# Moving the LSTM cell value that ScalarE reads into PSUM, with a separate SBUF copy for the next step

A Trainium2 kernel in raw Bass, reviewed for correctness before it was run.

## The reference

~~~python
import numpy as np
import jax
import jax.numpy as jnp
def _softmax(x, axis=-1):
    return jax.nn.softmax(x, axis=axis)
def _gelu(x):
    return jax.nn.gelu(x, approximate=True)
def _silu(x):
    return jax.nn.silu(x)
def _sigmoid(x):
    return jax.nn.sigmoid(x)
def _layernorm(x, axis=-1, eps=1e-05):
    m = jnp.mean(x, axis=axis, keepdims=True)
    v = jnp.var(x, axis=axis, keepdims=True)
    return (x - m) / jnp.sqrt(v + eps)
def _scatter_add(tgt, idx, src, axis=0):
    return tgt.at[idx].add(src)
def _segment_sum(src, seg, n):
    return jax.ops.segment_sum(src, seg, n)
kernel_name = 'mk_cond_resid_d4_seqx_r2_8e0f27'
def setup_inputs(seed: int=0):
    np.random.seed(seed)
    _w = jnp.asarray
    def _rec_inputs():
        import jax
        import jax.numpy as jnp
        _rk = jax.random.key(seed)
        x = -7.109e-05 + 0.9999 * jax.random.normal(jax.random.fold_in(_rk, 1), (4, 1024, 512), jnp.float32)
        _lenS = 1024 - jax.random.randint(jax.random.fold_in(_rk, 7), (4,), 0, max(1, 1024 // 4) + 1, jnp.int32)
        _lenS2 = 1024 - jax.random.randint(jax.random.fold_in(_rk, 8), (4,), 0, max(1, 1024 // 4) + 1, jnp.int32)
        cond_1024 = 0.00191187 + 0.999416 * jax.random.normal(jax.random.fold_in(_rk, 11), (4, 512), jnp.float32)
        return (x, cond_1024)
    x, cond_1024 = _rec_inputs()
    def _L0_cond_setup():
        import jax, jax.numpy as jnp
        import numpy as np
        N, T, D, H = (128, 128, 512, 512)
        key = jax.random.key(seed)
        k1, k2, k3, k4 = jax.random.split(key, 4)
        x = jax.random.normal(k1, (N, T, D), dtype=jnp.float32)
        h0 = jax.random.normal(k2, (N, H), dtype=jnp.float32)
        Wx = jax.random.normal(k3, (D, H), dtype=jnp.float32) / jnp.sqrt(jnp.float32(D))
        Wh = jax.random.normal(k4, (H, H), dtype=jnp.float32) / jnp.sqrt(jnp.float32(H))
        b = jnp.zeros((H,), dtype=jnp.float32)
        return {'x': x, 'h0': h0, 'Wx': Wx, 'Wh': Wh, 'b': b}
    _L0_cond_all = _L0_cond_setup()
    _L0_cond_in = {k: v for k, v in _L0_cond_all.items() if k in ('Wx', 'Wh', 'b')}
    del _L0_cond_all
    def _L1_cond_setup():
        import jax, jax.numpy as jnp
        import numpy as np
        key = jax.random.key(seed)
        ks = jax.random.split(key, 8)
        B, L, D, N, K = (4, 2048, 512, 64, 4)
        return {'x': jax.random.normal(ks[0], (B, L, D), dtype=jnp.float32), 'conv_w': jax.random.normal(ks[1], (K, 1, D), dtype=jnp.float32) * 0.1, 'conv_b': jnp.zeros((D,), dtype=jnp.float32), 'Wp': jax.random.normal(ks[2], (D, 2 * N), dtype=jnp.float32) * (1.0 / np.sqrt(D)), 'bp': jnp.zeros((2 * N,), dtype=jnp.float32), 'Ws': jax.random.normal(ks[3], (D, N), dtype=jnp.float32) * (1.0 / np.sqrt(D)), 'bs': jnp.zeros((N,), dtype=jnp.float32), 'A_log': jax.random.normal(ks[4], (N,), dtype=jnp.float32) * 0.02, 'dt_log': jax.random.normal(ks[5], (N,), dtype=jnp.float32) * 0.02, 'Wo': jax.random.normal(ks[6], (N, D), dtype=jnp.float32) * (1.0 / np.sqrt(N)), 'bo': jnp.zeros((D,), dtype=jnp.float32)}
    _L1_cond_all = _L1_cond_setup()
    _L1_cond_in = {k: v for k, v in _L1_cond_all.items() if k in ('conv_b', 'Wp', 'bp', 'Ws', 'bs', 'A_log', 'dt_log', 'Wo', 'bo')}
    del _L1_cond_all
    def _L2_cond_setup():
        import jax, jax.numpy as jnp
        import numpy as np
        N, T, D, H = (64, 256, 512, 512)
        key = jax.random.key(seed)
        k1, k2, k3, k4 = jax.random.split(key, 4)
        x = jax.random.normal(k1, (N, T, D), dtype=jnp.float32)
        h0 = jax.random.normal(k2, (N, H), dtype=jnp.float32)
        Wx = jax.random.normal(k3, (D, 4 * H), dtype=jnp.float32) / np.sqrt(D)
        Wh = jax.random.normal(k4, (H, 4 * H), dtype=jnp.float32) / np.sqrt(H)
        b = jnp.zeros((4 * H,), dtype=jnp.float32)
        return {'x': x, 'h0': h0, 'Wx': Wx, 'Wh': Wh, 'b': b}
    _L2_cond_all = _L2_cond_setup()
    _L2_cond_in = {k: v for k, v in _L2_cond_all.items() if k in ('Wx', 'Wh', 'b')}
    del _L2_cond_all
    def _L3_cond_setup():
        import jax, jax.numpy as jnp
        import numpy as np
        B, T, D = (128, 32, 512)
        ADA, INTER, RANK = (512, 512, 8)
        LN_EPS = 1e-05
        def _layernorm(x, g, b):
            mu = jnp.mean(x, axis=-1, keepdims=True)
            var = jnp.var(x, axis=-1, keepdims=True)
            return (x - mu) * jax.lax.rsqrt(var + LN_EPS) * g + b
        key = jax.random.key(seed)
        ks = jax.random.split(key, 9)
        return {'x': jax.random.normal(ks[0], (B, T, D), dtype=jnp.float32), 'ada_emb': jax.random.normal(ks[1], (B, ADA), dtype=jnp.float32), 'base_layer': jax.random.normal(ks[2], (D, D), dtype=jnp.float32), 'w1': jax.random.normal(ks[3], (ADA, INTER), dtype=jnp.float32) * 0.02, 'b1': jnp.zeros((INTER,), dtype=jnp.float32), 'w2': jax.random.normal(ks[4], (INTER, 2 * D * RANK), dtype=jnp.float32) * 0.02, 'b2': jnp.zeros((2 * D * RANK,), dtype=jnp.float32), 'ln_g': jnp.ones((ADA,), dtype=jnp.float32), 'ln_b': jnp.zeros((ADA,), dtype=jnp.float32)}
    _L3_cond_all = _L3_cond_setup()
    _L3_cond_in = {k: v for k, v in _L3_cond_all.items() if k in ('base_layer', 'w1', 'b1', 'w2', 'b2', 'ln_g', 'ln_b')}
    del _L3_cond_all
    return {'x': x, 'cond_1024': cond_1024, 'L0_cond_Wx': _L0_cond_in['Wx'], 'L0_cond_Wh': _L0_cond_in['Wh'], 'L0_cond_b': _L0_cond_in['b'], 'L1_cond_conv_b': _L1_cond_in['conv_b'], 'L1_cond_Wp': _L1_cond_in['Wp'], 'L1_cond_bp': _L1_cond_in['bp'], 'L1_cond_Ws': _L1_cond_in['Ws'], 'L1_cond_bs': _L1_cond_in['bs'], 'L1_cond_A_log': _L1_cond_in['A_log'], 'L1_cond_dt_log': _L1_cond_in['dt_log'], 'L1_cond_Wo': _L1_cond_in['Wo'], 'L1_cond_bo': _L1_cond_in['bo'], 'L2_cond_Wx': _L2_cond_in['Wx'], 'L2_cond_Wh': _L2_cond_in['Wh'], 'L2_cond_b': _L2_cond_in['b'], 'L3_cond_base_layer': _L3_cond_in['base_layer'], 'L3_cond_w1': _L3_cond_in['w1'], 'L3_cond_b1': _L3_cond_in['b1'], 'L3_cond_w2': _L3_cond_in['w2'], 'L3_cond_b2': _L3_cond_in['b2'], 'L3_cond_ln_g': _L3_cond_in['ln_g'], 'L3_cond_ln_b': _L3_cond_in['ln_b']}
def reference(x, cond_1024, L0_cond_Wx, L0_cond_Wh, L0_cond_b, L1_cond_conv_b, L1_cond_Wp, L1_cond_bp, L1_cond_Ws, L1_cond_bs, L1_cond_A_log, L1_cond_dt_log, L1_cond_Wo, L1_cond_bo, L2_cond_Wx, L2_cond_Wh, L2_cond_b, L3_cond_base_layer, L3_cond_w1, L3_cond_b1, L3_cond_w2, L3_cond_b2, L3_cond_ln_g, L3_cond_ln_b):
    import jax
    import jax.numpy as jnp
    def _L0_cond_ref(x, h0, Wx, Wh, b):
        import jax, jax.numpy as jnp
        import numpy as np
        N, T, D, H = (128, 128, 512, 512)
        xW = jnp.einsum('ntd,dh->nth', x, Wx) + b
        def step(prev_h, xw_t):
            next_h = jnp.tanh(xw_t + prev_h @ Wh)
            return (next_h, next_h)
        _, hs = jax.lax.scan(step, h0, jnp.swapaxes(xW, 0, 1))
        return jnp.swapaxes(hs, 0, 1)
    def _L1_cond_ref(x, conv_w, conv_b, Wp, bp, Ws, bs, A_log, dt_log, Wo, bo):
        import jax, jax.numpy as jnp
        import numpy as np
        B, L, D = x.shape
        K = conv_w.shape[0]
        N = Ws.shape[1]
        x_pad = jnp.pad(x, ((0, 0), (K - 1, 0), (0, 0)))
        conv = conv_b + sum((x_pad[:, k:k + L, :] * conv_w[k, 0] for k in range(K)))
        proj = conv @ Wp + bp
        B_t = jax.nn.softplus(proj[..., :N])
        C_t = jnp.tanh(proj[..., N:])
        u = x @ Ws + bs
        A = -jax.nn.softplus(A_log)
        dt = jax.nn.softplus(dt_log)
        decay = 1.0 + dt * A
        def step(state, inputs):
            u_t, b_t, c_t = inputs
            state = decay * state + dt * b_t * u_t
            return (state, c_t * state)
        init = jnp.zeros((B, N), dtype=x.dtype)
        xs = tuple((jnp.swapaxes(a, 0, 1) for a in (u, B_t, C_t)))
        _, ys = jax.lax.scan(step, init, xs, unroll=4)
        y = jnp.swapaxes(ys, 0, 1)
        return y @ Wo + bo
    def _L2_cond_ref(x, h0, Wx, Wh, b):
        import jax, jax.numpy as jnp
        import numpy as np
        N, T, D, H = (64, 256, 512, 512)
        Hdim = h0.shape[1]
        xW = jnp.einsum('ntd,dg->ntg', x, Wx) + b
        c0 = jnp.zeros_like(h0)
        def step(carry, xw_t):
            prev_h, prev_c = carry
            A = xw_t + prev_h @ Wh
            i = jax.nn.sigmoid(A[:, 0:Hdim])
            f = jax.nn.sigmoid(A[:, Hdim:2 * Hdim])
            o = jax.nn.sigmoid(A[:, 2 * Hdim:3 * Hdim])
            g = jnp.tanh(A[:, 3 * Hdim:4 * Hdim])
            next_c = f * prev_c + i * g
            next_h = o * jnp.tanh(next_c)
            return ((next_h, next_c), next_h)
        _, hs = jax.lax.scan(step, (h0, c0), jnp.swapaxes(xW, 0, 1))
        return jnp.swapaxes(hs, 0, 1)
    def _L3_cond_ref(x, ada_emb, base_layer, w1, b1, w2, b2, ln_g, ln_b):
        import jax, jax.numpy as jnp
        import numpy as np
        B, T, D = (128, 32, 512)
        ADA, INTER, RANK = (512, 512, 8)
        LN_EPS = 1e-05
        def _layernorm(x, g, b):
            mu = jnp.mean(x, axis=-1, keepdims=True)
            var = jnp.var(x, axis=-1, keepdims=True)
            return (x - mu) * jax.lax.rsqrt(var + LN_EPS) * g + b
        b, t, d = x.shape
        ae = _layernorm(ada_emb, ln_g, ln_b)
        h = jax.nn.gelu(ae @ w1 + b1, approximate=False)
        xw = h @ w2 + b2
        x_a, x_b = jnp.split(xw, 2, axis=-1)
        x_a = x_a.reshape(b, d, RANK)
        x_b = x_b.reshape(b, d, RANK)
        layer = base_layer[None, :, :] + jnp.einsum('bdr,bkr->bdk', x_a, x_b)
        out = jnp.einsum('btc,bco->bto', x, layer)
        return x + out
    x = x + _L0_cond_ref(x, cond_1024, L0_cond_Wx, L0_cond_Wh, L0_cond_b)
    x = x + _L1_cond_ref(x, cond_1024[:, None, :], L1_cond_conv_b, L1_cond_Wp, L1_cond_bp, L1_cond_Ws, L1_cond_bs, L1_cond_A_log, L1_cond_dt_log, L1_cond_Wo, L1_cond_bo)
    x = x + _L2_cond_ref(x, cond_1024, L2_cond_Wx, L2_cond_Wh, L2_cond_b)
    x = x + _L3_cond_ref(x, cond_1024, L3_cond_base_layer, L3_cond_w1, L3_cond_b1, L3_cond_w2, L3_cond_b2, L3_cond_ln_g, L3_cond_ln_b)
    return x
_drawn_inputs = setup_inputs
def setup_inputs(seed=0):
    import zlib
    import numpy as np
    out = dict(_drawn_inputs(seed))
    spreads = {'L0_cond_b': (0.0, 0.1),
     'L1_cond_conv_b': (0.0, 0.1),
     'L1_cond_bp': (0.0, 0.1),
     'L1_cond_bs': (0.0, 0.1),
     'L1_cond_bo': (0.0, 0.1),
     'L2_cond_b': (0.0, 0.551),
     'L3_cond_b1': (0.0, 0.513),
     'L3_cond_b2': (0.0, 0.1),
     'L3_cond_ln_g': (1.0, 0.6),
     'L3_cond_ln_b': (0.0, 0.8)}
    factors = {'L1_cond_A_log': 7.019, 'L1_cond_dt_log': 4.992}
    for name, (base, spread) in spreads.items():
        noise = np.random.default_rng([zlib.crc32(name.encode()), seed]).standard_normal(out[name].shape)
        drawn = base * np.exp(spread * noise) if base else spread * noise
        out[name] = jnp.asarray(drawn.astype(out[name].dtype))
    for name, factor in factors.items():
        out[name] = (out[name] * factor).astype(out[name].dtype)
    return out
~~~

## The kernel before

This version passed the check below.

Parts that the change does not touch are left out, as marked.

~~~python
import numpy as np
import concourse.bass as bass
from concourse import mybir
from contextlib import ExitStack
F32 = mybir.dt.float32
F16 = mybir.dt.float16
U32 = mybir.dt.uint32
ALU = mybir.AluOpType
ACT = mybir.ActivationFunctionType
AX = mybir.AxisListType
RMAX = bass.bass_isa.ReduceOp.max
P = 128
NB, T, D = 4, 1024, 512
CT = 32
NCH = T // CT
TOK = NB * CT
KB = D // P
QC = 32
NQ = P // QC
G = 4
GB = G * KB
NS = 64
TAPS = 4
RANK = 8
LN_EPS = 1e-5
H_SCALE = 4096.0
R_SCALE = 8192.0
NH = 2
HB = KB // NH
HG = G * HB
HW = HG * QC
RW = KB * QC
LO = 16
XS = 2 * LO
PIECES = [(a, a + 4) for a in range(0, CT, 4)]
# ... lines 36 to 38 left out
WQ = W2C // NQ
DP = WQ // RANK
W2BUFS = 3
VROWS = 56
XT_STEP = 4
HALO_STEP = 14
OUT_STEPS = [5, 11, 28, 29]
OUT_FREE_STEP = 8
SSM_MMS = [("u", TAPS - 1, b) for b in range(KB)] + [(c, k, b) for c in "BC" for k in range(TAPS) for b in range(KB)]
SSM_CUTS = [0, 9, 18, 27, 36]
EXP_STEP = 2
SERIES_STEP = 3
CT_STEP = 5
L0_STEPS = [6, 7, 8, 10]
X1_STEP = 6
WO_STEP = 9
X2_STEP = 10
HOLD_STEPS = [30, 31]
HS = CT * NB // 2
HT = HS // 2
LOG1P = (1.9999999998028126, 0.66666679307440023, 0.39998690902876916, 0.28620722106320493, 0.21393250697162652, 0.24413067815745709)
ARRIVE_STEP = 20
L2_STEP = 12
W1_STEP = 1
GELU_STEP = 2
W2_STEPS = [5 + -(-5 * q // 4) for q in range(W2N)]
LMAX_STEP = 5
LMAX_W = 1024
LMAX_N = KB * G * D // LMAX_W
LSCALE_STEP = LMAX_STEP + LMAX_N
LSPLIT_STEP = LSCALE_STEP + 3
H0_STEPS = [LSPLIT_STEP + G * (k + 1) for k in range(KB)]
WPK_STEP = 3
CB_STEP = 9
SSM_PREP_STEP = CT - 1
LAYER_STEP = CT
FIRST_HOLD = 6
# ... lines 76 to 78 left out
FIRST_FULL, LAST_FULL = 4, NCH - 3
assert (LAST_FULL + 1 - FIRST_FULL) % 2 == 0
HEAD = list(range(0, FIRST_FULL))
TAIL = list(range(LAST_FULL + 1, NCH + 3))
def resid_stack_kernel(nc, x, cond, l0_Wx, l0_Wh, l0_b, conv_b, Wp, bp, Ws, bs, A_log, dt_log, Wo, bo,
                       l2_Wx, l2_Wh, l2_b, base, w1, b1, w2, b2, ln_g, ln_b, out):
    ctx = ExitStack()
    with ctx:
        def sb(name, shape, dt=F32):
            return ctx.enter_context(nc.sbuf_tensor(name, shape, dt))
        def pb(name):
            return ctx.enter_context(nc.psum_tensor(name, [P, 512], F32))
        def sem(name):
            return ctx.enter_context(nc.semaphore(name))
        stage = sb("stage", [P, 3 * 2048])
        def reuse(at):
            return stage[:, at * KB * TOK:(at + 1) * KB * TOK]
        whl = sb("lstm_Wh_parts", [P, KB, NH, 2, NQ, HW], F16)
        whr = sb("rnn_Wh_parts", [P, KB, 2, NQ, RW], F16)
        wxl = sb("lstm_Wx", [P, KB, G * D])
        wxr = sb("rnn_Wx", [P, KB, D])
# ... lines 100 to 115 left out
        xscale_r = sb("rnn_in_scale", [P, 1])
        b_lsc = sb("b_lstm_scaled", [P, NH, G, HB])
        spt = sb("softplus_A_dt", [P, 2])
        decay = sb("decay", [P, CT])
# ... lines 120 to 131 left out
        HALO = TAPS - 1
# ... lines 133 to 146 left out
        tr = [[sb(f"lstm_sums_{h}{e}", [P, HG, XS + NB]) for e in range(2)] for h in range(NH)]
        gate = [sb(f"lstm_gates_2c{h}", [P, G + 1, HB * NB]) for h in range(NH)]
        cell = [t[:, G, :] for t in gate]
        prod = [sb(f"lstm_ig_fc{h}", [P, 2, HB * NB]) for h in range(NH)]
        o_s = [sb(f"lstm_o_scaled{h}", [P, HB * NB]) for h in range(NH)]
        tc = [sb(f"lstm_tanh_c{h}", [P, HB * NB]) for h in range(NH)]
        zabs, zmax, ez, den, rden, sr, qr, bt, ct, drive, pol_a, pol_b, st_ = [
            stage[:, 3 * 512 + HS * q:3 * 512 + HS * (q + 1)] for q in range(13)]
        wpk = stage[:, 6 * 512:10 * 512].rearrange("p (k b c) -> p k b c", k=TAPS, b=KB)
        wo2 = stage[:, 10 * 512:11 * 512]
        y = stage[:, 11 * 512:11 * 512 + TOK].rearrange("p (t n) -> p t n", n=NB)
        states = st_.rearrange("p (t n) -> p t n", n=2)
        st0 = sb("state0", [P, 2])
        spw = sb("softplus_work", [P, 9, 2])
        whl32 = wxl
        xl_flat = [t[:, :, :, :].rearrange("p t g n -> p (t g n)") for t in xl]
        w1s = xl_flat[1].rearrange("p (k n) -> p k n", k=KB)
        w2s = [layer[:, q, :, :].rearrange("p k d -> p (k d)") for q in range(W2BUFS)]
        whr32 = layer[:, W2BUFS - 1, :, :]
        xw = xl_flat[0].rearrange("p (e r a d) -> p e r a d", e=2, r=RANK, d=DP)
        xab = sb("x_a", [RANK, NB, D])
        xbb = xl_flat[1][0:RANK, :].rearrange("p (n d) -> p n d", n=NB)
        baseI = layer[:, NB - 1, :, :]
        crow, lnc, lnq = [t[0:NB, :, :, :].rearrange("p b t n -> p (b t n)") for t in (x2, x2s[0], x3s[0])]
        stat = sb("ln_stat", [NB, 8])
        aeT = sb("aeT", [P, KB, QC])
        hmT = sb("hmT", [P, KB, QC])
        hm_arg = sb("hm_arg", [P, KB, QC])
        psL0, psL1, psR, psOut, psX, psS, psA, psB = [pb(n) for n in
            ("ps_lstm0", "ps_lstm1", "ps_rnn", "ps_out", "ps_x", "ps_ssm", "ps_lstm_in_a", "ps_lstm_in_b")]
        psL = (psL0, psL1)
        arg_r = psR[:, RW:RW + KB * NB].rearrange("p (g n) -> p g n", n=NB)
        arg = [psL0[:, HW + h * HG * NB:HW + (h + 1) * HG * NB].rearrange("p (g n) -> p g n", n=NB) for h in range(NH)]
        psI = (psA, psB)
        d_rnnw, d_rnnx, d_x0, d_rows, d_crow, d_lstmw, d_w1, d_wx, d_ssm, d_xab, d_base, d_b2 = [sem(n) for n in
            ("d_rnnw", "d_rnnx", "d_x0", "d_rows", "d_crow", "d_lstmw", "d_w1", "d_wx", "d_ssm", "d_xab", "d_base", "d_b2")]
        d_w2 = [sem(f"d_w2_{q}") for q in range(W2BUFS)]
        q_id, q_vec, q_cleared = [sem(n) for n in ("q_id", "vec_chain", "cleared")]
        (rows_mm, x0_mm, x0_t, xr0_mm, rmax, rmax_all, r_scaled, r_hi, r_split, rnn_h0_mm, ln_var, ln_std, ln_rows, ln_mm, ln_t,
         w1_mm, hm_t, hm_ready, w2_mm, xw_ready, lmax_s, lmax_all, l_scaled, l_src, l_hi, l_split, lstm_h0_mm, ab_exp,
         ssm_consts, layer_mm, layer_ready, wpk_ready, cb_mm, cb_ready, lmax_row, lmax_top) = [sem(n) for n in (
            "rows_mm", "x0_mm", "x0_ready", "xr0_mm", "rnn_max", "rnn_max_all", "rnn_scaled", "rnn_hi", "rnn_split", "rnn_h0_mm",
            "ln_var", "ln_std", "ln_rows", "ln_mm", "ln_ready", "w1_mm", "hm_arg_ready", "hm_ready", "w2_mm", "xw_ready", "lstm_max",
            "lstm_max_all", "lstm_scaled", "lstm_src", "lstm_hi", "lstm_split", "lstm_h0_mm", "ab_exp", "ssm_consts",
            "layer_mm", "layer_ready", "wpk_ready", "cb_mm", "cb_ready", "lstm_max_row", "lstm_max_top")]
        arrive = sem("engines_arrived")
        x_arrived = sem("x_arrived")
        go = {e: sem(f"go_{e}") for e in ("pe", "act", "vec", "pool")}
        names = [f"{n}{h}" for h in range(NH) for n in ("lstm_mm", "lstm_summed", "lstm_gated", "lstm_cell", "lstm_tanhc",
                                                        "lstm_h_ready", "lstm_in_ready")]
        names += ["rnn_mm", "rnn_x_filled", "rnn_summed", "rnn_tanh", "rnn_h_ready", "vec_done", "pool_done", "act_done",
                  "xT_mm", "xT_ready", "l0_mm", "l0_ready", "b_mm", "c_mm", "exp_ready", "ct_ready", "y_ready", "wo_mm",
                  "x2_ready", "l2_mm", "l2_ready", "out_mm", "out_ready", "out_stored", "x1_ready", "x3_ready", "next_x_arrived"]
        sets = [{n: sem(f"{n}_{e}") for n in names} for e in range(2)]
        set_range = []
        for e in range(2):
            nums = sorted(s.num for s in sets[e].values())
            assert nums == list(range(nums[0], nums[0] + len(nums)))
            set_range.append(range(nums[0], nums[-1] + 1))
        block = ctx.enter_context(nc.Block())
        def rows(w):
            return w.rearrange("(k p) n -> p k n", p=P)
# ... lines 209 to 276 left out
        def _(pool):
# ... lines 278 to 286 left out
            def body(_i, par, known, w, p):
# ... lines 288 to 293 left out
                Q = nc.gpsimd
# ... lines 295 to 355 left out
        def _(act):
# ... lines 357 to 376 left out
            act.dma_start(xrow[:, :], x.rearrange("n (i t) d -> i n t d", t=CT)[1]).then_inc(x_arrived, 16)
            nc.scalar.activation(stat[:, 6:7], stat[:, 2:3], ACT.Tanh).then_inc(ln_std, 1)
            act.wait_ge(r_scaled, 1)
            for k in range(KB):
                nc.scalar.activation(whr[:, k, 0, :, :].rearrange("p j (b c) -> p j b c", b=KB),
                                     whr32[:, k, :].rearrange("p (b j c) -> p j b c", b=KB, c=QC),
                                     ACT.Identity, scale=wscale[:, 0:1]).then_inc(r_hi, 1)
            act.wait_ge(r_scaled, 2)
            for m in range(KB):
                act.wait_ge(xr0_mm, m // 2 + 1)
                nc.scalar.activation(xr[0][:, m, :, :], (psA, psB)[m // 2][:, TOK * m:TOK * (m + 1)].rearrange("p (t n) -> p t n", n=NB),
                                     ACT.Identity, bias=b_rsc[:, m:m + 1], scale=xscale_r[:, :]).then_inc(x0_t, 1)
            gate_scale = act.alloc_register("gate_scale")
            rnn_scale = act.alloc_register("rnn_scale")
            act.reg_load(rnn_scale, unscale[0:1, 0:1].bitcast(U32))
            A = nc.scalar
            def body(_i, par, known, w, p):
                S, S_last = sets[par], sets[1 - par]
                def hidden_layer():
                    act.wait_ge(hm_t, 1)
                    for m in range(KB):
                        A.activation(hmT[:, m, 0:NB], hm_arg[:, m, 0:NB], ACT.Gelu, bias=b1T[:, m:m + 1]).then_inc(hm_ready, 1)
                def low_rank_rows(g):
                    act.wait_ge(w2_mm, KB * (g + 1))
                    A.activation(xw[:, g // (W2G // 2), :, g % (W2G // 2), :],
                                 (psB, psOut)[g % 2][:, 0:WQ].rearrange("p (d r) -> p r d", r=RANK), ACT.Copy).then_inc(xw_ready, 1)
                def lstm_weights(u):
                    k, g = u // G, u % G
                    src = whl32[:, k, g * D:(g + 1) * D]
                    if u == 0:
                        act.wait_ge(l_scaled, 1)
                    A.activation(src, src, ACT.Identity, scale=lgate[:, g // (G - 1):g // (G - 1) + 1]).then_inc(l_src, 1)
                    act.wait_ge(l_src, u + 1)
                    for h in range(NH):
                        A.activation(whl[:, k, h, 0, :, g * HB * QC:(g + 1) * HB * QC].rearrange("p j (b c) -> p j b c", b=HB),
                                     src.rearrange("p (h b j c) -> p h j b c", h=NH, b=HB, j=NQ)[:, h], ACT.Copy).then_inc(l_hi, 1)
                def gates(h, s):
                    act.wait_ge(S[f"lstm_summed{h}"], s + 1)
                    A.activation(gate[h][:, 0:G, :].rearrange("p g q -> p (g q)"), psL0[:, HW + h * HG * NB:HW + (h + 1) * HG * NB],
                                 ACT.Tanh, scale=gate_scale).then_inc(S[f"lstm_gated{h}"], 1)
                def out_gate(h, s):
                    act.wait_ge(S[f"lstm_gated{h}"], s + 1)
                    A.activation(o_s[h][:, :], gate[h][:, 2, :], ACT.Copy, scale=H_SCALE, bias=H_SCALE)
                def tanh_cell(h, s):
                    act.wait_ge(S[f"lstm_cell{h}"], s + 1)
                    A.activation(tc[h][:, :], cell[h], ACT.Tanh, scale=0.5).then_inc(S[f"lstm_tanhc{h}"], 1)
                for s in range(CT):
                    if w["lstm"]:
                        gates(0, s)
                        out_gate(0, s)
                        gates(1, s)
                        tanh_cell(0, s)
                        out_gate(1, s)
                        tanh_cell(1, s)
                    if s == 0 and p["rnn"]:
                        act.wait_ge(S_last["x1_ready"], len(PIECES))
                    if w["rnn"]:
                        act.wait_ge(S["rnn_summed"], s + 1)
                        A.activation(hr[:, :, s, :], arg_r, ACT.Tanh, scale=rnn_scale).then_inc(S["rnn_tanh"], 1)
                    if s == ARRIVE_STEP:
                        act.sem_inc(arrive, 1)
                    if known == 0:
                        if s == GELU_STEP:
                            hidden_layer()
                        if s in W2_STEPS and W2_STEPS.index(s) % KB == KB - 1:
                            low_rank_rows(W2_STEPS.index(s) // KB)
                        if LSPLIT_STEP <= s < LSPLIT_STEP + KB * G:
                            lstm_weights(s - LSPLIT_STEP)
                        if WPK_STEP <= s < WPK_STEP + TAPS * KB // 2:
                            if s == WPK_STEP:
                                act.wait_ge(d_ssm, 16 * 4)
                            for u in range(2 * (s - WPK_STEP), 2 * (s - WPK_STEP + 1)):
                                k, b = u // KB, u % KB
                                A.activation(wpk[:, k, b, :], wp[:, b, :], ACT.Copy, scale=condT[:, b, k:k + 1]).then_inc(wpk_ready, 1)
                        if s == SSM_PREP_STEP - 1:
                            A.activation(spw[:, 0, :], ab, ACT.Abs).then_inc(ab_exp, 1)
                            act.wait_ge(ab_exp, 1)
                            A.activation(spw[:, 1, :], spw[:, 0, :], ACT.Exp, scale=-1.0).then_inc(ab_exp, 1)
                            act.reg_load(gate_scale, unscale[0:1, 1:2].bitcast(U32))
                    if w["l0"]:
# ... lines 457 to 461 left out
                        if s - 1 in L0_STEPS:
                            m = L0_STEPS.index(s - 1)
                            act.wait_ge(S["l0_mm"], m + 1)
                            A.activation(xr[1 - par][:, m, :, :],
                                         (psA, psX if known == 0 else psB)[m % 2][:, TOK * m:TOK * (m + 1)].rearrange("p (t n) -> p t n", n=NB),
                                         ACT.Identity, bias=b_rsc[:, m:m + 1], scale=xscale_r[:, :]).then_inc(S["l0_ready"], 1)
                    if w["mid"]:
                        if s == EXP_STEP:
                            act.wait_ge(S["b_mm"], 1)
                            A.activation(zabs, psS[:, 0:HS], ACT.Abs, bias=b_BC[:, 0:1]).then_inc(S["act_done"], 1)
                            act.wait_ge(S["act_done"], 1)
                            A.activation(ez, zabs, ACT.Exp, scale=-1.0).then_inc(S["exp_ready"], 1)
                        if s == EXP_STEP + 1:
                            A.activation(zmax, psS[:, 0:HS], ACT.Relu, bias=b_BC[:, 0:1]).then_inc(S["exp_ready"], 1)
                        if s == CT_STEP:
                            act.wait_ge(S["c_mm"], 1)
                            A.activation(ct, psB[:, 0:HS], ACT.Tanh, bias=b_BC[:, 1:2]).then_inc(S["ct_ready"], 1)
                        if X2_STEP <= s < X2_STEP + 2:
                            act.wait_ge(S["wo_mm"], 1)
# ... lines 481 to 483 left out
                        if s == X2_STEP + 2:
                            act.wait_ge(S["x2_ready"], KB)
                            if p["lstm"]:
                                act.wait_ge(S_last["x3_ready"], len(PIECES))
                            A.activation(x2s[1 - par], x2[:, :, :, :], ACT.Copy, scale=2 * H_SCALE)
                        if L2_STEP < s <= L2_STEP + GB:
                            u = s - L2_STEP - 1
                            g, b = u // KB, u % KB
                            h, hb = b // HB, b % HB
                            act.wait_ge(S["l2_mm"], u + 1)
                            A.activation(xl[1 - par][:, :, h * HG + g * HB + hb, :],
                                         psI[b % 2][:, TOK * b:TOK * (b + 1)].rearrange("p (t n) -> p t n", n=NB), ACT.Identity,
                                         bias=b_lsc[:, h, g, hb:hb + 1],
                                         scale=xscale[:, g // (G - 1):g // (G - 1) + 1]).then_inc(S["l2_ready"], 1)
                    if p["out"] and s == OUT_FREE_STEP:
                        act.wait_ge(S_last["out_stored"], 16 * NB)
                    if w["out"] and s == OUT_STEPS[-1] + 1:
                        act.wait_ge(S["out_mm"], 1)
                        A.activation(orow[:, :], psOut[:, :], ACT.Copy, scale=0.5 / H_SCALE).then_inc(S["out_ready"], 1)
                next_chunk(act, "act")
            pipeline(act, body)
        @block.vector
        def _(vec):
# ... lines 507 to 512 left out
            V = nc.vector
            CLEAR = [hrs[:, :, :], hls[:, :, :], cell[0], cell[1], st0[:, :], x1T[0][:, :, :, :], psL0[:, :], psL1[:, :], psR[:, :],
# ... lines 515 to 524 left out
            prep(V.reduce_sum(stat[:, 4:5], lnq[:, :], axis=AX.X))
            V.tensor_scalar(stat[:, 2:3], stat[:, 4:5], 1.0 / D, LN_EPS, ALU.mult, ALU.add).then_inc(ln_var, 1)
            vec.wait_ge(d_rnnw, 16)
            V.tensor_reduce(wmax[:, 0:1], whr32.rearrange("p k n -> p (k n)"), AX.X, ALU.max, apply_absolute_value=True).then_inc(rmax, 1)
# ... lines 529 to 556 left out
            for k in range(KB):
                V.tensor_scalar(aeT[:, k, 0:NB], psS[:, 64 + NB * k:64 + NB * (k + 1)], ln_gT[:, k:k + 1], ln_bT[:, k:k + 1],
                                ALU.mult, ALU.add).then_inc(ln_t, 1)
            def prepare(r):
                if r == W1_STEP:
                    vec.wait_ge(w1_mm, 1)
                    V.transpose(hm_arg[:, :, :], psB[:, 0:RW].rearrange("p (g c) -> p g c", c=QC)).then_inc(hm_t, 1)
                if LMAX_STEP <= r < LMAX_STEP + LMAX_N:
                    u = r - LMAX_STEP
# ... lines 566 to 571 left out
                if r == LSCALE_STEP:
                    vec.wait_ge(lmax_row, 1)
                    V.tensor_reduce(wmaxa[0:1, 1:2], psL1[0:1, 0:P], AX.X, ALU.max).then_inc(lmax_top, 1)
                if r == LSCALE_STEP + 1:
                    vec.wait_ge(lmax_all, 1)
                    prep(V.tensor_copy(wmaxa[:, 1:2], psL1[:, P:P + 1]))
                    scales(1, H_SCALE)
                if r == LSCALE_STEP + 2:
# ... lines 580 to 587 left out
                if LSPLIT_STEP < r <= LSPLIT_STEP + KB * G:
                    u = r - LSPLIT_STEP - 1
                    k, g = u // G, u % G
                    s4 = whl32[:, k, g * D:(g + 1) * D].rearrange("p (h b j c) -> p h j b c", h=NH, b=HB, j=NQ)
                    hi0, lo0, hi1, lo1 = [whl[:, k, h, e, :, g * HB * QC:(g + 1) * HB * QC].rearrange("p j (b c) -> p j b c", b=HB)
                                          for h in range(NH) for e in range(2)]
                    vec.wait_ge(l_hi, NH * u + 1)
# ... lines 595 to 597 left out
                if r == CB_STEP + 1:
                    vec.wait_ge(cb_mm, 1)
                    V.tensor_tensor(b_BC[:, :], nvec[:, 0:2], psL0[:, 0:2], ALU.add).then_inc(cb_ready, 1)
                if SSM_PREP_STEP <= r < SSM_PREP_STEP + 4:
                    a_exp, a_max, a_den, a_s, a_q, a_0, a_1 = [spw[:, q, :] for q in range(1, 8)]
                    if r == SSM_PREP_STEP:
                        vec.wait_ge(ab_exp, 2)
                        prep(V.tensor_scalar(a_max, ab, 0.0, None, ALU.max), wait=False)
                        prep(V.tensor_scalar(a_den, a_exp, 2.0, None, ALU.add))
                        prep(V.reciprocal(a_den, a_den))
                    if r == SSM_PREP_STEP + 1:
                        prep(V.tensor_tensor(a_s, a_exp, a_den, ALU.mult))
                        prep(V.tensor_tensor(a_q, a_s, a_s, ALU.mult))
                        prep(V.tensor_scalar(a_0, a_q, LOG1P[5], None, ALU.mult))
                        prep(V.scalar_tensor_tensor(out=a_1, in0=a_0, scalar=LOG1P[4], in1=a_q, op0=ALU.add, op1=ALU.mult))
                    if r == SSM_PREP_STEP + 2:
                        prep(V.scalar_tensor_tensor(out=a_0, in0=a_1, scalar=LOG1P[3], in1=a_q, op0=ALU.add, op1=ALU.mult))
                        prep(V.scalar_tensor_tensor(out=a_1, in0=a_0, scalar=LOG1P[2], in1=a_q, op0=ALU.add, op1=ALU.mult))
                        prep(V.scalar_tensor_tensor(out=a_0, in0=a_1, scalar=LOG1P[1], in1=a_q, op0=ALU.add, op1=ALU.mult))
                        prep(V.scalar_tensor_tensor(out=a_1, in0=a_0, scalar=LOG1P[0], in1=a_s, op0=ALU.add, op1=ALU.mult))
                    if r == SSM_PREP_STEP + 3:
                        prep(V.tensor_tensor(spt[:, :], a_1, a_max, ALU.add))
                        prep(V.tensor_tensor(decay1[:, :], spt[:, 0:1], spt[:, 1:2], ALU.mult))
                        prep(V.tensor_scalar(decay1[:, :], decay1[:, :], -1.0, 1.0, ALU.mult, ALU.add))
                        prep(V.memset(decay[:, :], 1.0))
                        V.tensor_scalar(decay[:, :], decay[:, :], decay1[:, :], None, ALU.mult).then_inc(ssm_consts, 1)
                if r == LAYER_STEP:
                    vec.wait_ge(d_base, 16)
                    vec.wait_ge(q_id, 2)
                    for b in range(KB):
                        d = baseI[:, b, P * b:P * (b + 1)]
                        prep(V.scalar_tensor_tensor(out=d, in0=ident[:, :], scalar=2.0, in1=d, op0=ALU.mult, op1=ALU.add), wait=(b == KB - 1))
                if r > LAYER_STEP and (r - LAYER_STEP) % 2 == 1:
                    u = (r - LAYER_STEP) // 2
                    vec.wait_ge(layer_mm, u + 1)
                    V.tensor_tensor(layer[:, u // KB, u % KB, :], psOut[:, :], baseI[:, u % KB, :], ALU.add
                                    ).then_inc(layer_ready, 1)
            def body(_i, par, known, w, p):
                S, S_last = sets[par], sets[1 - par]
                n = [0]
                def mark(ins):
                    n[0] += 1
                    ins.then_inc(S["vec_done"], 1)
                    return n[0]
                def half(t, h):
                    return t[:, h * HB:(h + 1) * HB]
                def transpose(h, s):
                    if known == 2 and s == 0:
                        vec.wait_ge(lstm_h0_mm, KB)
                    if s == 0:
                        vec.wait_ge(S[f"lstm_in_ready{h}"], 1)
                    vec.wait_ge(S[f"lstm_mm{h}"], s + 1)
                    return mark(V.transpose(tr[h][s % 2][:, :, 0:QC], psL[h][:, 0:HW].rearrange("p (g c) -> p g c", c=QC)))
                def reduce(h, s, at):
                    vec.wait_ge(S["vec_done"], at)
                    three = tr[h][s % 2][:, :, :].rearrange("p g (s n) -> p g s n", n=NB)[:, :, 0:XS // NB + 1:LO // NB, :]
                    V.tensor_reduce(arg[h], three.rearrange("p g s n -> p g n s"), AX.X, ALU.add
                                    ).then_inc(S[f"lstm_summed{h}"], 1)
                def products(h, s):
                    vec.wait_ge(S[f"lstm_gated{h}"], s + 1)
                    return mark(V.scalar_tensor_tensor(out=prod[h][:, :, :], in0=gate[h][:, 0:2, :], scalar=1.0,
                                                       in1=gate[h][:, G - 1:G + 1, :], op0=ALU.add, op1=ALU.mult))
                def new_cell(h, at):
                    vec.wait_ge(S["vec_done"], at)
                    V.scalar_tensor_tensor(out=cell[h], in0=prod[h][:, 1, :], scalar=0.5, in1=prod[h][:, 0, :],
                                           op0=ALU.mult, op1=ALU.add).then_inc(S[f"lstm_cell{h}"], 1)
                def next_x_filled(h, s):
                    if s + 1 < CT:
                        vec.wait_ge(S[f"lstm_in_ready{h}"], s + 2)
                def tanh_done(h, s):
                    vec.wait_ge(S[f"lstm_tanhc{h}"], s + 1)
                o3 = [t[:, :].rearrange("p (b n) -> p b n", b=HB) for t in o_s]
                t3 = [t[:, :].rearrange("p (b n) -> p b n", b=HB) for t in tc]
                def h_part(h, s):
                    return mark(V.tensor_tensor(half(hl, h)[:, :, s, :], o3[h], t3[h], ALU.mult))
                def hi_part(h):
                    return mark(V.tensor_tensor(half(hls, h)[:, :, 0:NB], o3[h], t3[h], ALU.mult))
                def lo_part(h, s, at):
                    vec.wait_ge(S["vec_done"], at)
                    V.tensor_tensor(half(hls, h)[:, :, LO:LO + NB], half(hl, h)[:, :, s, :], half(hls, h)[:, :, 0:NB], ALU.subtract
                                    ).then_inc(S[f"lstm_h_ready{h}"], 1)
                def ssm_stage(s, part):
                    if s == SERIES_STEP and part == 0:
                        vec.wait_ge(S["exp_ready"], 1)
                        m_den[0] = mark(V.tensor_scalar(den, ez, 2.0, None, ALU.add))
                    if s == SERIES_STEP and part == 2:
                        vec.wait_ge(S["vec_done"], m_den[0])
                        mark(V.reciprocal(rden[:, 0:HT], den[:, 0:HT]))
                    if s == SERIES_STEP + 1 and part == 0:
                        m_den[0] = mark(V.reciprocal(rden[:, HT:HS], den[:, HT:HS]))
                    if s == SERIES_STEP + 1 and part == 2:
                        vec.wait_ge(S["vec_done"], m_den[0])
                        at = mark(V.tensor_tensor(sr, ez, rden, ALU.mult))
                        vec.wait_ge(S["vec_done"], at)
                        m_q[0] = mark(V.tensor_tensor(qr, sr, sr, ALU.mult))
                    if s == SERIES_STEP + 2 and part == 0:
                        vec.wait_ge(S["vec_done"], m_q[0])
                        m_p[0] = mark(V.tensor_scalar(pol_a, qr, LOG1P[5], None, ALU.mult))
                    if s == SERIES_STEP + 2 and part == 2:
                        series(pol_b, pol_a, LOG1P[4], qr)
# ... lines 698 to 703 left out
                    if s == SERIES_STEP + 4 and part == 0:
                        vec.wait_ge(S["exp_ready"], 2)
                        vec.wait_ge(S["vec_done"], m_p[0])
                        m_p[0] = mark(V.tensor_tensor(bt, pol_b, zmax, ALU.add))
                    if s == SERIES_STEP + 4 and part == 2:
                        vec.wait_ge(S["vec_done"], m_p[0])
                        at = mark(V.scalar_tensor_tensor(out=drive, in0=psS[:, HS:2 * HS], scalar=b_u, in1=bt, op0=ALU.add, op1=ALU.mult))
                        vec.wait_ge(S["vec_done"], at)
                        scan(0)
                    if s == SERIES_STEP + 5 and part == 0:
                        m_p[0] = scan(1)
                    if s == SERIES_STEP + 5 and part == 2:
                        vec.wait_ge(S["vec_done"], m_p[0])
                        vec.wait_ge(S["ct_ready"], 1)
                        mark(V.tensor_copy(st0[:, :], states[:, CT - 1, :]))
                        if known == 1:
                            vec.wait_ge(q_id, 3)
# ... lines 721 to 725 left out
                def series(out_, in_, c, x_):
                    vec.wait_ge(S["vec_done"], m_p[0])
                    m_p[0] = mark(V.scalar_tensor_tensor(out=out_, in0=in_, scalar=c, in1=x_, op0=ALU.add, op1=ALU.mult))
                def scan(j):
                    dv = drive.rearrange("p (t n) -> p t n", n=2)
                    return mark(V.tensor_tensor_scan(states[:, :, j], decay[:, :], dv[:, :, j], st0[:, j:j + 1], ALU.mult, ALU.add))
                m_den, m_q, m_p = [0], [0], [0]
                def transpose_rnn(s):
# ... lines 734 to 736 left out
                    vec.wait_ge(S["rnn_mm"], s + 1)
                    return mark(V.transpose(tr_r[s % 2][:, :, 0:QC], psR[:, 0:RW].rearrange("p (g c) -> p g c", c=QC)))
                def reduce_rnn(s, at):
                    vec.wait_ge(S["vec_done"], at)
                    three = tr_r[s % 2][:, :, :].rearrange("p g (s n) -> p g s n", n=NB)[:, :, 0:XS // NB + 1:LO // NB, :]
                    V.tensor_reduce(arg_r, three.rearrange("p g s n -> p g n s"), AX.X, ALU.add).then_inc(S["rnn_summed"], 1)
                for s in range(CT):
                    if s == ARRIVE_STEP:
                        vec.sem_inc(arrive, 1)
                    if w["mid"] and not w["lstm"]:
                        ssm_stage(s, 0)
                    if w["lstm"]:
                        at = transpose(0, s)
                        reduce(0, s, at)
                        at = transpose(1, s)
                        p_at = products(0, s)
                        reduce(1, s, at)
                        new_cell(0, p_at)
                        if w["rnn"]:
                            r_at = transpose_rnn(s)
                        p_at = products(1, s)
                        tanh_done(0, s)
                        h_part(0, s)
                        next_x_filled(0, s)
                        at = hi_part(0)
                        new_cell(1, p_at)
                        lo_part(0, s, at)
                        if w["mid"]:
                            ssm_stage(s, 0)
                        tanh_done(1, s)
                        hi_part(1)
                        next_x_filled(1, s)
                        at = h_part(1, s)
                        if w["rnn"]:
                            reduce_rnn(s, r_at)
                        lo_part(1, s, at)
                    elif w["rnn"]:
                        r_at = transpose_rnn(s)
                        reduce_rnn(s, r_at)
                    if w["mid"]:
                        ssm_stage(s, 2)
                    if w["rnn"]:
                        vec.wait_ge(S["rnn_tanh"], s + 1)
                        at = mark(V.tensor_scalar(hrs[:, :, 0:NB], hr[:, :, s, :], R_SCALE, None, ALU.mult))
                        vec.wait_ge(S["vec_done"], at)
                        V.scalar_tensor_tensor(out=hrs[:, :, LO:LO + NB], in0=hr[:, :, s, :], scalar=R_SCALE, in1=hrs[:, :, 0:NB],
                                               op0=ALU.mult, op1=ALU.subtract).then_inc(S["rnn_h_ready"], 1)
                    if known in (0, 1):
                        prepare(CT * known + s)
                next_chunk(vec, "vec")
            pipeline(vec, body)
        @block.tensor
        def _(pe):
            mm = nc.tensor.matmul
            def hold(n, bank=psS):
                for _ in range(n):
                    mm(bank[:, 3 * TOK:4 * TOK], ident[:, :], ident[:, :], start=True, stop=True)
            pe.wait_ge(q_id, 2)
            hold(FIRST_HOLD, psOut)
            pe.wait_ge(d_x0, 16)
            for b in range(KB):
                last = x_transpose(mm, xrow, psX, ident, b)
            last.then_inc(x0_mm, 1)
            pe.wait_ge(d_rows, 16 * 12)
# ... lines 801 to 822 left out
            def prepare(r):
                if r == W1_STEP:
# ... lines 825 to 827 left out
                    for k in range(KB):
                        for j in range(NQ):
                            last = mm(psB[QC * j:QC * (j + 1), 0:RW], aeT[:, k, :], w1s[:, k, :].rearrange("p (b j c) -> p j b c", j=NQ, c=QC)[:, j],
                                      start=(k == 0), stop=(k == KB - 1), tile_position=(0, QC * j))
                    last.then_inc(w1_mm, 1)
# ... lines 833 to 858 left out
                if r == LSCALE_STEP:
                    pe.wait_ge(lmax_s, 1)
                    mm(psL1[0:1, 0:P], wmax[:, 1:2], ident[:, :], start=True, stop=True).then_inc(lmax_row, 1)
                if r == LSCALE_STEP + 1:
                    pe.wait_ge(lmax_top, 1)
                    mm(psL1[:, P:P + 1], ident[0:1, 0:1].to_broadcast([1, P]), wmaxa[0:1, 1:2], start=True, stop=True).then_inc(lmax_all, 1)
                if r in H0_STEPS:
                    k = H0_STEPS.index(r)
# ... lines 867 to 869 left out
                    pe.wait_ge(l_src, G * (k + 1))
                    w5 = whl32[:, k, :].rearrange("p (g h b j c) -> p h j g b c", g=G, h=NH, b=HB, j=NQ)
                    for h in range(NH):
                        for j in range(NQ):
# ... lines 874 to 885 left out
            def body(_i, par, known, w, p):
                S, S_last = sets[par], sets[1 - par]
                for s in range(CT):
# ... lines 889 to 961 left out
                    if w["mid"] and s < len(SSM_CUTS) - 1:
# ... lines 963 to 968 left out
                        for q in range(SSM_CUTS[s], SSM_CUTS[s + 1]):
# ... lines 970 to 972 left out
                            for h in range(2):
                                o_ = dict(u=psS[NS * h:NS * (h + 1), HS:2 * HS], B=psS[NS * h:NS * (h + 1), 0:HS],
                                          C=psB[NS * h:NS * (h + 1), 0:HS])[c]
# ... lines 976 to 1033 left out
N_CLEAR = 13
_INS = ['x', 'cond_1024', 'L0_cond_Wx', 'L0_cond_Wh', 'L0_cond_b', 'L1_cond_conv_b', 'L1_cond_Wp', 'L1_cond_bp',
# ... lines 1036 to 1038 left out
def kernel(**inputs):
# ... lines 1040 to 1043 left out
    for name in _INS:
        a = np.ascontiguousarray(inputs[name])
        arrays[f"in_{name}"] = a
        args.append(nc.dram_tensor(f"in_{name}", a.shape, mybir.dt.from_np(a.dtype), kind="ExternalInput").ap())
    out = nc.dram_tensor("out_0", (NB, T, D), F32, kind="ExternalOutput").ap()
# ... lines 1049 to 1052 left out
~~~

## The change

ScalarE sits closer to PSUM, so the new cell value is written to spare PSUM columns and the `ACT.Tanh` on the recurrent critical path reads it from there. Half 0 uses columns of `psL1` and half 1 columns of `psR`, banks that are idle at that point of the step. The persistent SBUF cell, which the next step's gate products need, is recomputed from `prod` by `keep_cell` at the end of the step, off the critical path.

~~~diff
--- before.py
+++ after.py
@@ -177,8 +177,9 @@
         psL = (psL0, psL1)
         arg_r = psR[:, RW:RW + KB * NB].rearrange("p (g n) -> p g n", n=NB)
         arg = [psL0[:, HW + h * HG * NB:HW + (h + 1) * HG * NB].rearrange("p (g n) -> p g n", n=NB) for h in range(NH)]
         psI = (psA, psB)
+        cell_p = [psL1[:, HW:HW + HB * NB], psR[:, RW + KB * NB:RW + KB * NB + HB * NB]]
         d_rnnw, d_rnnx, d_x0, d_rows, d_crow, d_lstmw, d_w1, d_wx, d_ssm, d_xab, d_base, d_b2 = [sem(n) for n in
             ("d_rnnw", "d_rnnx", "d_x0", "d_rows", "d_crow", "d_lstmw", "d_w1", "d_wx", "d_ssm", "d_xab", "d_base", "d_b2")]
         d_w2 = [sem(f"d_w2_{q}") for q in range(W2BUFS)]
         q_id, q_vec, q_cleared = [sem(n) for n in ("q_id", "vec_chain", "cleared")]
@@ -418,9 +419,9 @@
                     act.wait_ge(S[f"lstm_gated{h}"], s + 1)
                     A.activation(o_s[h][:, :], gate[h][:, 2, :], ACT.Copy, scale=H_SCALE, bias=H_SCALE)
                 def tanh_cell(h, s):
                     act.wait_ge(S[f"lstm_cell{h}"], s + 1)
-                    A.activation(tc[h][:, :], cell[h], ACT.Tanh, scale=0.5).then_inc(S[f"lstm_tanhc{h}"], 1)
+                    A.activation(tc[h][:, :], cell_p[h], ACT.Tanh, scale=0.5).then_inc(S[f"lstm_tanhc{h}"], 1)
                 for s in range(CT):
                     if w["lstm"]:
                         gates(0, s)
                         out_gate(0, s)
@@ -658,10 +659,13 @@
                     return mark(V.scalar_tensor_tensor(out=prod[h][:, :, :], in0=gate[h][:, 0:2, :], scalar=1.0,
                                                        in1=gate[h][:, G - 1:G + 1, :], op0=ALU.add, op1=ALU.mult))
                 def new_cell(h, at):
                     vec.wait_ge(S["vec_done"], at)
-                    V.scalar_tensor_tensor(out=cell[h], in0=prod[h][:, 1, :], scalar=0.5, in1=prod[h][:, 0, :],
+                    V.scalar_tensor_tensor(out=cell_p[h], in0=prod[h][:, 1, :], scalar=0.5, in1=prod[h][:, 0, :],
                                            op0=ALU.mult, op1=ALU.add).then_inc(S[f"lstm_cell{h}"], 1)
+                def keep_cell(h):
+                    mark(V.scalar_tensor_tensor(out=cell[h], in0=prod[h][:, 1, :], scalar=0.5, in1=prod[h][:, 0, :],
+                                                op0=ALU.mult, op1=ALU.add))
                 def next_x_filled(h, s):
                     if s + 1 < CT:
                         vec.wait_ge(S[f"lstm_in_ready{h}"], s + 2)
                 def tanh_done(h, s):
@@ -769,8 +773,10 @@
                         at = h_part(1, s)
                         if w["rnn"]:
                             reduce_rnn(s, r_at)
                         lo_part(1, s, at)
+                        keep_cell(0)
+                        keep_cell(1)
                     elif w["rnn"]:
                         r_at = transpose_rnn(s)
                         reduce_rnn(s, r_at)
                     if w["mid"]:
~~~

## The check

The check is the build for the chip, then a run in the instruction-level simulator with its race detector on. The run must end, and the outputs must be finite and agree with the reference within bounds. The ways it can end:

A. it passes
B. a data race: two accesses to the same memory (SBUF, PSUM or DRAM) that nothing orders, a PSUM bank conflict among them
C. a semaphore race: a wait that different increments can meet, or an increment or clear that is not ordered with a wait and can change what the wait sees
D. deadlock or hang: instructions wait on each other for ever, whether the build finds the cycle, the simulator stops, or the run times out
E. NaN or inf turns up in an output or on the way
F. wrong values: finite, but they differ from the reference by more than the check allows
G. a read of memory that was never written or still holds another tile's data, or an access out of bounds
H. the build refuses the kernel: no space, an operand or instruction that the hardware rules do not allow, or a check of the builder such as low-precision accumulation
I. the chip stops the program with an error

## The review, before the run

**Layout.** HW = 4·2·32 = 256, RW = 128, KB·NB = 16 and HB·NB = 8. `cell_p[0]` is `psL1[:, 256:264]`, above the matmul columns 0:256. `cell_p[1]` is `psR[:, 144:152]`, above `arg_r` at 128:144. Both fit in 512 columns, overlap nothing visible and match the [P, 8] shapes of `prod[h][:, 1, :]` and `tc[h]`. They are fp32, so the VectorE write to PSUM is legal, and both tensor inputs are in SBUF.

**psL1, PE against VectorE and ScalarE.** The Trainium skill's PSUM page makes any two engines in one bank and quadrant a collision, even at different columns, so order must hold per bank.
- `new_cell(0, p_at)` follows `transpose(1, s)`, which waits for `lstm_mm1` ≥ s+1. PE has finished step s in this bank.
- ScalarE reads after `lstm_cell0`.
- PE's step s+1 needs `hls`. Its first half is written only after `tanh_done(0, s)`, and `lo_part` then raises `lstm_h_ready0`. ScalarE's read is therefore finished.
- VectorE's next touch of psL1 is `transpose(1, s+1)`, later still.

**psR.**
- `new_cell(1, p_at)` follows `transpose_rnn(s)`, which waits for `rnn_mm` ≥ s+1.
- The previous read of `arg_r` ended before the wait on `rnn_tanh` in step s-1.
- `reduce_rnn` writes psR after `tanh_done(1, s)`, so it does not meet the `tanh_cell(1)` read.
- PE's next RNN matmul needs `rnn_h_ready`, the last VectorE work of the step.
- In chunks 32 and 33 the RNN is off and no visible code but `new_cell(1, p_at)` writes psR.

**Write after read on `cell_p`.** `new_cell(h, s+1)` comes after `tanh_done(h, s)`, across chunk ends too.

**SBUF cell.** `products(h, s)` reads the old cell. `new_cell` waits for its mark, and `keep_cell` writes only after that. `prod[h]` still holds step s, and the arithmetic is the same as before. The columns written are `gate[h][:, G, :]`, disjoint from ScalarE's `0:G`. ScalarE no longer reads `cell`.

**keep_cell to the next products.** Both calls go through `mark`, so `n[0]` counts them. In step s+1, `reduce(0, s+1, at)` waits for a count that includes both, before `products(0, s+1)`. Earlier saved counts stay valid because marks are issued in order.

**Chunk ends.** With the RNN on, the wait after the `hrs` mark covers `keep_cell` at s = 31. From chunk 32 to 33 no wait on the old set covers it. In chunk 33, `reduce(0, 0, at)` waits for the transpose's increment, issued later on the same engine. The passing kernel already relies on such coverage: `out_gate` has no increment and is covered by the later `tanh_cell`.

**Counts.** `vec_done` grows by 2 per LSTM step. A chunk with LSTM and RNN goes from 10 to 12 marks per step, 384 plus about 20 for the SSM, from roughly 340 before. All visible waits use returned counts. `lstm_cell` and `lstm_tanhc` still advance once per step.

**Initial state.** `CLEAR` still zeroes `cell[0]` and `cell[1]`, and `cell_p` is written before each read. The one-time preparation uses psL1 only in chunks 0 and 1, while the LSTM starts at `known == 2`.

**Least trusted place.** At s = 31 of chunk 33 the two `vec_done` increments of `keep_cell` are awaited by nothing. In chunk 34 VectorE visibly does only `vec.sem_inc(arrive, 1)`. If the hidden pool code clears that set there, increment and clear are ordered only by VectorE's queue order. No visible wait uses that set's `vec_done` afterwards, so a wrong result cannot follow, though a strict semaphore check might object. The second doubt is a hidden PE filler matmul into psL1 or psR. The visible `hold` calls use psS by default and psOut.

Chances: A 85%, B 5%, C 5%, D 1%, E 0.5%, F 1.5%, G 0.5%, H 1%, I 0.5%.

Forecast: A

## The result

The version failed with a semaphore race.

~~~text
SemaphoreRace: SP (I-314) clears semaphore 220:vec_done_1 from 320 to 0 but is not ordered after these increments of it, which may then land after it:
  DVE (I-17158) (incremented it to 319)
  DVE (I-17159) (incremented it to 320)
~~~

## The repair

A later version passed the same check. Against the failing version:

~~~diff
--- before.py
+++ after.py
@@ -657,20 +657,20 @@
                 def products(h, s):
                     vec.wait_ge(S[f"lstm_gated{h}"], s + 1)
                     return mark(V.scalar_tensor_tensor(out=prod[h][:, :, :], in0=gate[h][:, 0:2, :], scalar=1.0,
                                                        in1=gate[h][:, G - 1:G + 1, :], op0=ALU.add, op1=ALU.mult))
                 def new_cell(h, at):
                     vec.wait_ge(S["vec_done"], at)
                     V.scalar_tensor_tensor(out=cell_p[h], in0=prod[h][:, 1, :], scalar=0.5, in1=prod[h][:, 0, :],
                                            op0=ALU.mult, op1=ALU.add).then_inc(S[f"lstm_cell{h}"], 1)
                 def keep_cell(h):
-                    mark(V.scalar_tensor_tensor(out=cell[h], in0=prod[h][:, 1, :], scalar=0.5, in1=prod[h][:, 0, :],
-                                                op0=ALU.mult, op1=ALU.add))
+                    return mark(V.scalar_tensor_tensor(out=cell[h], in0=prod[h][:, 1, :], scalar=0.5, in1=prod[h][:, 0, :],
+                                                       op0=ALU.mult, op1=ALU.add))
                 def next_x_filled(h, s):
                     if s + 1 < CT:
                         vec.wait_ge(S[f"lstm_in_ready{h}"], s + 2)
                 def tanh_done(h, s):
                     vec.wait_ge(S[f"lstm_tanhc{h}"], s + 1)
                 o3 = [t[:, :].rearrange("p (b n) -> p b n", b=HB) for t in o_s]
                 t3 = [t[:, :].rearrange("p (b n) -> p b n", b=HB) for t in tc]
                 def h_part(h, s):
                     return mark(V.tensor_tensor(half(hl, h)[:, :, s, :], o3[h], t3[h], ALU.mult))
@@ -769,32 +769,34 @@
                             ssm_stage(s, 0)
                         tanh_done(1, s)
                         hi_part(1)
                         next_x_filled(1, s)
                         at = h_part(1, s)
                         if w["rnn"]:
                             reduce_rnn(s, r_at)
                         lo_part(1, s, at)
                         keep_cell(0)
-                        keep_cell(1)
+                        kept_at = keep_cell(1)
                     elif w["rnn"]:
                         r_at = transpose_rnn(s)
                         reduce_rnn(s, r_at)
                     if w["mid"]:
                         ssm_stage(s, 2)
                     if w["rnn"]:
                         vec.wait_ge(S["rnn_tanh"], s + 1)
                         at = mark(V.tensor_scalar(hrs[:, :, 0:NB], hr[:, :, s, :], R_SCALE, None, ALU.mult))
                         vec.wait_ge(S["vec_done"], at)
                         V.scalar_tensor_tensor(out=hrs[:, :, LO:LO + NB], in0=hr[:, :, s, :], scalar=R_SCALE, in1=hrs[:, :, 0:NB],
                                                op0=ALU.mult, op1=ALU.subtract).then_inc(S["rnn_h_ready"], 1)
                     if known in (0, 1):
                         prepare(CT * known + s)
+                if w["lstm"]:
+                    vec.wait_ge(S["vec_done"], kept_at)
                 next_chunk(vec, "vec")
             pipeline(vec, body)
         @block.tensor
         def _(pe):
             mm = nc.tensor.matmul
             def hold(n, bank=psS):
                 for _ in range(n):
                     mm(bank[:, 3 * TOK:4 * TOK], ident[:, :], ident[:, :], start=True, stop=True)
             pe.wait_ge(q_id, 2)
~~~

## Which parts matter

Each of these was run through the same check:

- only the part of the repair at lines 666 to 667 (from `mark(V.scalar_tensor_tensor(out=cell[h], in0=prod[h][:, 1, :], scalar=`) of the failing version: failed with a semaphore race, as before
- only the part of the repair at lines 778 to 778 (from `keep_cell(1)`) of the failing version: failed with a semaphore race, as before
- the repair without its part at lines 792 to 792 (from `next_chunk(vec, "vec")`) of the failing version: failed with a semaphore race, as before

## Why

The fault is the pair of calls at the end of the LSTM branch, `keep_cell(0)` and `keep_cell(1)`. Each goes through `mark`, which does `ins.then_inc(S["vec_done"], 1)`, and both results are dropped. In an LSTM chunk without the RNN, no later wait in that chunk reaches those last two counts.

The numbers in the message fix the place. A step with the LSTM on, and the RNN and SSM off, makes ten marks: `transpose(0)`, `transpose(1)`, `products(0)`, `products(1)`, `h_part(0)`, `hi_part(0)`, `hi_part(1)`, `h_part(1)` and the two `keep_cell` calls. Over 32 steps that is 320, the value SP cleared.

Step s = 31 starts at 310. `h_part(1, s)` brings the count to 318, and `lo_part(1, s, at)` waits for 318. `keep_cell(0)` makes it 319 and `keep_cell(1)` makes it 320. These are exactly the increments the message calls unordered.

With the RNN on as well, a step makes twelve marks and a chunk at least 384, so those chunks do not fit. Chunk 33, which has the LSTM alone and uses the odd set, fits. The definition of `w` is left out, so this rests on the counts.

In the version before the change, the last mark of such a chunk was `h_part(1, s)`, number 8 · 32 = 256. The `vec.wait_ge(S["vec_done"], at)` in `lo_part` observed it. VectorE had therefore seen every increment land before it went on to `next_chunk(vec, "vec")`. After the change the last two could still be in flight when it went on. SP cleared the set later with nothing between that proved they had landed. In the simulated run they had landed, since the clear goes from 320 to 0. The checker objects that the order is not guaranteed.

Chunks with the RNN are covered by the wait after the `hrs` mark, whose count lies above the `keep_cell` counts. In all but the last LSTM step of a chunk, the next `reduce(0, s, at)` does the same.

The operative line of the repair is `vec.wait_ge(S["vec_done"], kept_at)`, under `if w["lstm"]:`, before `next_chunk(vec, "vec")`. On the last trip of the failing chunk `kept_at` is 320. Each increment adds one, so the wait passes only when 319 and 320 have both landed. Whatever VectorE signals afterwards then carries that fact.

The runs agree. The repair without this wait fails as before. The `return` in `keep_cell` alone fails, and `kept_at = keep_cell(1)` alone fails. Those two lines only carry the number to the wait. This is a cure and not a silencing: the missing order between increment and clear is now made.

The move of the cell into `cell_p` in PSUM stays as it was in the repaired version, which passes. The write to PSUM is not itself the fault, though it is the reason `keep_cell` was added.

The evidence does not settle which signal SP waits on before the clear, because `next_chunk`, the SP code and the handling of `arrive` are left out. It also does not settle why `vec_done_0` was not named. Chunk 32 ends the same way, with the LSTM on and the RNN off. A likely reason is that chunk 33 follows with VectorE work that is waited on, while the last chunk has no visible marked work of that kind (not run).

## On a chip

On a chip an increment that lands after the clear would leave `vec_done_1` at 1 or 2, and the PSUM page of the Trainium skill says a sequencer instruction may fire when earlier engine work is only dispatched, so a sequencer signal from VectorE after `keep_cell`, such as `vec.sem_inc(arrive, 1)`, is no proof of completion. In the code shown, no wait uses `vec_done_1` after chunk 33, since `TAIL` ends at chunk 34, so no wrong output follows from the lines shown. Whether the gap could ever be long enough, and whether a later launch would meet the leftover count, is not shown.

## The review in hindsight

The review found the place and chose another letter. Under "Least trusted place" it wrote that at s = 31 of chunk 33 the two increments "are awaited by nothing", and then closed it with "so a wrong result cannot follow, though a strict semaphore check might object". That weighed the outputs, while the check runs a race detector whose objects include a clear not ordered with an increment. Harmless values do not answer that question.

A precedent given under "Chunk ends" does not carry over to the clear: "The passing kernel already relies on such coverage: `out_gate` has no increment". That passage is about the order of the data, and nothing in the result contradicts it. An instruction without an increment leaves no increment for a clear to race with, so it is no precedent for the increments of `keep_cell`.

The right comparison was with the last `vec_done` mark before the change. That was `h_part(1, s)`, and `lo_part` waited for it. The code shown thus had every `vec_done` increment of such a chunk observed by its own engine before `next_chunk`, and the change broke that rule. Counting ten marks per step gives 318 waited for and 320 made, which pointed to C, though `next_chunk` was not shown. The layout, the bank order and the arithmetic were judged safe, and the repaired version, which keeps them, passed.

## What to carry to other kernels

When instructions that increment a semaphore are appended to the end of a loop body, count the highest value any wait reaches against the highest value made, in the last trip and for every variant of the body. If the semaphore is later cleared, the signal that lets the clear go must prove that every increment has landed. A variant with fewer stages can lose a wait that covers the increments in all the others. A final wait on the last count before the hand-over was what passed here; returning the count without waiting on it failed.
